# A change to a kernel

A Trainium2 kernel in raw Bass. Each change is traced through the code before it is run; then its result is given, and at the end why.

## The kernel

This version passes the check below. Parts that the changes do not touch are left out, as marked.

~~~python
from contextlib import ExitStack
import concourse.bass as bass
from concourse import mybir
P = 128
ALU = mybir.AluOpType
ACT = mybir.ActivationFunctionType
AX = mybir.AxisListType
BF16 = mybir.dt.bfloat16
F32 = mybir.dt.float32
I32 = mybir.dt.int32
ROUND = 1.5 * 2.0 ** 23
EPS = 1e-5
SQRT7 = 7.0 ** 0.5
LOG2E = 1.4426950408889634
LN2_HI, LN2_LO = 0.693145751953125, 1.42860677e-06
TWO_PI = (6.28125, 0.0019352436065673828, 6.3618434e-08)
HALF_PI = 1.5707963267948966
def adaln_ffn(nc, x, length, log_dt, C, log_A_real, A_imag, Dskip,
              w_gate, w_up, w_down, s_gate, s_up, s_down, out):
    B, H, L = x.shape
    N = log_A_real.shape[1]
    I = w_gate.shape[0]
    assert B * 2 == P and L == 4 * P and N * 2 == P and w_gate.shape[1] == L
    T = B * H // P
    KB = L // P
    IB = -(-I // P)
    IR = I - (IB - 1) * P
    HG = H // 2
    JB = 32
    JA = L // JB
    CH = [(0, 464), (464, 464), (928, I - 928)]
    NC = len(CH)
    IG = -(-IB // 2)
    SPLIT = 6
    IT_SPLIT = 6
    k_back = nc.dram_tensor("k_back", [H, L + P], F32, kind="Internal")
    with ExitStack() as ctx:
        def sb(name, shape, dt=F32):
            return ctx.enter_context(nc.sbuf_tensor(name, shape, dt))
        def psum(name):
            return ctx.enter_context(nc.psum_tensor(name, [P, 512], F32))
        def sem(name):
            return ctx.enter_context(nc.semaphore(name))
        gate_ps = [psum("gate_ps0"), psum("gate_ps1")]
        up_ps = [psum("up_ps0"), psum("up_ps1")]
        tr_act_ps = psum("tr_act_ps")
        tr_dve_ps = psum("tr_dve_ps")
        conv_ps = psum("conv_ps")
        down_ps = psum("down_ps")
        wt_ps = [up_ps[0], up_ps[1], gate_ps[0], gate_ps[1]]
        DOWN_ACT, DOWN_DVE = (0, 1, 3, 5), (2, 4)
        def down_bank(g):
            return conv_ps if g in DOWN_DVE else down_ps
        ident = sb("ident", [P, P])
        ident_bf = sb("ident_bf", [P, P], BF16)
        averaging = sb("averaging", [P, P])
        zeros = sb("zeros", [HG, P])
        round_col = sb("round_col", [P, 1])
        unround_col = sb("unround_col", [P, 1])
        steps = sb("steps", [P, L])
        par_in = sb("par_in", [HG, 5, 2, N])
# ... lines 62 to 80 left out
        cs = sb("cs", [P, 2, HG])
        c1 = sb("c1", [P, 2, HG])
        c2 = sb("c2", [P, 2, HG])
        f = sb("f", [P, 2, 2 * HG, JB + 1])
# ... lines 85 to 89 left out
        k_sb = sb("k_sb", [3 * 32, HG, JB])
        raw = [sb("raw_gate", [P, IB, L]), sb("raw_up", [P, IB, L]), sb("raw_down", [P, KB, I])]
        tern = [sb("tern_gate", [P, IB, L], BF16), sb("tern_up", [P, IB, L], BF16),
                sb("tern_down", [P, KB, I], BF16)]
        gate_t = sb("gate_t", [P, KB, I], BF16)
        up_t = sb("up_t", [P, KB, I], BF16)
        down_t = sb("down_t", [P, IB, L], BF16)
        wsum = sb("wsum", [P, 3, 2])
        weps = sb("weps", [P, 3])
        winv = sb("winv", [P, 3])
        scl = sb("scl", [P, 3])
        wscale = sb("wscale", [P, 3])
        wscale_dn = sb("wscale_dn", [P, 1])
        len_i = sb("len_i", [P, 1], I32)
        lens = sb("lens", [P, 1])
# ... lines 105 to 148 left out
        par_turned = sem("par_turned")
        par_copied = sem("par_copied")
        tables_ready = sem("tables_ready")
        k_summed = sem("k_summed")
        k_ready = sem("k_ready")
        w_summed = sem("w_summed")
        w_mean_ps = sem("w_mean_ps")
        winv_ready = sem("winv_ready")
        w_rounded = sem("w_rounded")
        w_tern = [sem(f"w_tern{m}") for m in range(2)]
        w_turned = sem("w_turned")
        w_copied = sem("w_copied")
        down_tern = [sem(f"down_tern{i}") for i in range(2)]
        down_turned = sem("down_turned")
        down_act_copied = sem("down_act_copied")
        down_dve_copied = sem("down_dve_copied")
        xt_turned = sem("xt_turned")
        xt_copied = sem("xt_copied")
        conv_done = sem("conv_done")
        y_masked = sem("y_masked")
        y_summed = sem("y_summed")
        yscale_ready = sem("yscale_ready")
# ... lines 171 to 184 left out
        def wait(eng, s, v):
            if not isinstance(v, int) or v > 0:
                eng.wait_ge(s, v)
        def weight_part(m, i):
            first, n = (SPLIT * P, I) if m == 2 else (SPLIT, IB)
            cut = slice(0, first) if i == 0 else slice(first, n)
            return (slice(None), slice(None), cut) if m == 2 else (slice(None), cut, slice(None))
        def rows(t, tile, half):
            return t[:, bass.ds(2 * tile + half, 1), :].rearrange("b h s -> b (h s)")
        FIRST, LOOP0, LOOP1, LAST = -2, 2, T - 2, T
        def iterations(eng, body, last=LAST):
            for m in range(0, LOOP0):
                body(m, m // 2, m % 2, m)
            with eng.Fori(LOOP0 // 2, LOOP1 // 2) as i:
                for p in range(2):
                    body(2 * i + p, i, p, None)
            for m in range(LOOP1, last + 1):
                body(m, m // 2, m % 2, m)
        def down_blocks(g):
            c, bank = 2 * g, down_bank(g)[:].bitcast(BF16)
            if c < IB - 1:
                return down_t[:, c:c + 2, :], bank.rearrange("p (c o) -> p c o", c=2)
            return down_t[0:IR, c, :], bank[0:IR, 0:L]
        PAR_LOADS, REST_LOADS = 5, 7
        K_EARLY = 4
        K_PARTS = [(0, 0, K_EARLY), (0, K_EARLY, HG), (1, 0, HG)]
        block = ctx.enter_context(nc.Block())
        @block.sync
        def _(sp):
# ... lines 214 to 219 left out
            def load_x(tile, j, p):
                for half in range(2):
                    sp.dma_start(x_in[p][half * B:(half + 1) * B, :], rows(x, tile, half)).then_inc(x_loaded[p], 16)
            def load_inner(m, w):
                full = w[0:(IB - 1) * P, :].rearrange("(c p) k -> p c k", p=P)
                sp.dma_start(raw[m][:, 0:SPLIT, :], full[:, 0:SPLIT, :]).then_inc(w_loaded[m][0], 16)
                sp.dma_start(raw[m][:, SPLIT:IB - 1, :], full[:, SPLIT:, :]).then_inc(w_loaded[m][1], 16)
                sp.dma_start(raw[m][0:IR, IB - 1, :], w[(IB - 1) * P:I, :]).then_inc(w_loaded[m][1], 16)
            load_inner(0, w_gate)
            load_inner(1, w_up)
# ... lines 230 to 232 left out
            for i in range(2):
                s = weight_part(2, i)
                sp.dma_start(raw[2][s], down_rows[s]).then_inc(w_loaded[2][i], 16)
            sp.wait_ge(zeros_ready, 1)
            for g in range(2):
                heads = k_back.ap()[g * HG:(g + 1) * HG]
                sp.dma_start(heads[:, L:L + P], zeros[:]).then_inc(k_zeroed, 16)
            def load_toep(tile, p):
                src = bass.AP(k_back, (2 * tile) * (L + P), [[1, P], [L + P, 2], [1, L]])
                sp.dma_start(toep[p][:], src).then_inc(toep_loaded[p], 16)
            def store_k(i):
                g, h0, h1 = K_PARTS[i]
                sp.wait_ge(k_ready, i + 1)
                dst = k_back.ap()[g * HG + h0:g * HG + h1, 0:L].rearrange("h (a b) -> a h b", b=JB)
                sp.dma_start(dst, k_sb[32 * i:32 * i + JA, h0:h1, :]).then_inc(k_stored[i], 16)
# ... lines 248 to 256 left out
            def body(m, j, p, k):
                n = m + 2
                if k is None or k < T - 2:
                    sp.wait_ge(xt_turned, n - 1)
                    load_x(n, j + 1, p)
                    sp.wait_ge(conv_done, n - 1)
                    load_toep(n, p)
                if k is None or k >= 2:
                    sp.wait_ge(out_ready, m - 1)
                    for half in range(2):
                        sp.dma_start(rows(out, m - 2, half), o_sb[p][half * B:(half + 1) * B, :]).then_inc(stored[p], 16)
                if k is None or k < T:
                    for half in range(2):
                        sp.dma_start(x_res[p][half * B:(half + 1) * B, :], rows(x, m, half)).then_inc(res_loaded[p], 16)
# ... lines 271 to 274 left out
        def _(pool):
            nc.gpsimd.memset(ident[:], 0.0).then_inc(pool_consts, 1)
            nc.gpsimd.iota(steps_i, pattern=[[1, L]], base=0, channel_multiplier=0).then_inc(pool_consts, 1)
            pool.wait_ge(pool_consts, 1)
            nc.gpsimd.affine_select(out=ident[:], in_=ident[:], compare_op=ALU.not_equal, fill=1.0, base=0,
                                    pattern=[[-1, P]], channel_multiplier=1).then_inc(pool_consts, 1)
            for dst, src in (
                (d_in[0:1], Dskip[0:HG].rearrange("(a h) -> a h", a=1)),
                (d_in[N:N + 1], Dskip[HG:H].rearrange("(a h) -> a h", a=1)),
                (len_i[0:B], length.rearrange("(b a) -> b a", a=1)),
                (len_i[B:P], length.rearrange("(b a) -> b a", a=1)),
                (scl[:, 0:1], bass.AP(s_gate.tensor, 0, [[0, P], [1, 1]])),
                (scl[:, 1:2], bass.AP(s_up.tensor, 0, [[0, P], [1, 1]])),
                (scl[:, 2:3], bass.AP(s_down.tensor, 0, [[0, P], [1, 1]])),
            ):
                pool.dma_start(dst, src).then_inc(rest_loaded, 16)
            def weight_round(m, i):
                pool.wait_ge(winv_ready, m + 1)
                s = weight_part(m, i)
                nc.gpsimd.tensor_scalar(raw[m][s], raw[m][s], winv[:, m:m + 1], ROUND,
                                        ALU.mult, ALU.add).then_inc(w_rounded, 1)
            def weight_unround(m, i):
                pool.wait_ge(w_rounded, 5)
                s = weight_part(m, i)
                nc.gpsimd.tensor_scalar(tern[m][s], raw[m][s], 1.0, -ROUND,
                                        ALU.mult, ALU.add).then_inc(down_tern[i], 1)
            weight_round(0, 0)
            steps_done = [0]
            def step(ins):
                ins.then_inc(pool_step, 1)
                steps_done[0] += 1
                pool.wait_ge(pool_step, steps_done[0])
            def both(a):
                return a.broadcast_to([P, 2, HG])
            tt = nc.gpsimd.tensor_tensor
            pool.wait_ge(cs_inputs, 1)
            w = f[:, :, 0:HG, 1]
            tt(c1[:], w, both(par[:, 2:3]), ALU.mult)
            step(tt(c2[:], w, both(par[:, 3:4]), ALU.mult))
            tt(cs[:, 0], c1[:, 0], c2[:, 1], ALU.subtract)
            step(tt(cs[:, 1], c1[:, 1], c2[:, 0], ALU.add))
            tt(c1[:], cs[:], both(avec[:, 0:1]), ALU.mult)
            step(tt(c2[:], cs[:], both(avec[:, 1:2]), ALU.mult))
            tt(cs[:, 0], c1[:, 0], c2[:, 1], ALU.add)
            step(tt(cs[:, 1], c1[:, 1], c2[:, 0], ALU.subtract))
            tt(cs[:], cs[:], both(inv_a2[:, 2:3]), ALU.mult).then_inc(cs_ready, 1)
            weight_round(0, 1)
            for i in range(2):
                weight_round(1, i)
            weight_round(2, 1)
            weight_unround(2, 1)
        @block.tensor
        def _(pe):
            pe.wait_ge(pool_consts, 3)
            pe.wait_ge(par_packed, 1)
            for i in range(5):
                mm = pe.transpose(tr_act_ps[:, i * HG:(i + 1) * HG],
                                  par_in[:, i].rearrange("h g n -> h (g n)"), ident[0:HG, 0:HG])
            mm.then_inc(par_turned, 1)
            def mean(m):
                pe.wait_ge(w_summed, 2 * (m + 1))
                wait(pe, winv_ready, m)
                for i in range(2):
                    mm = pe.matmul(down_ps[:, m:m + 1], averaging[:], wsum[:, m, i:i + 1],
                                   start=(i == 0), stop=(i == 1))
                mm.then_inc(w_mean_ps, 1)
            def xt(n, j, p):
                pe.wait_ge(x_loaded[p], 32 * (j + 1))
                wait(pe, xt_copied, n)
                wait(pe, it_act_copied, n - 2)
                for i in range(KB):
                    mm = pe.transpose(tr_act_ps[:, i * P:(i + 1) * P], x_in[p][:, i * P:(i + 1) * P], ident[:])
                mm.then_inc(xt_turned, 1)
            def conv(n, j, p):
                pe.wait_ge(xt_copied, n + 1)
                pe.wait_ge(toep_loaded[p], 16 * (j + 1))
                wait(pe, y_masked, n)
                for i in range(KB):
                    for half in range(2):
                        mm = pe.matmul(conv_ps[half * B:(half + 1) * B, 0:L - i * P],
                                       x_t[:, i, half * B:(half + 1) * B], toep[p][:, half, i * P:L],
                                       start=(i == 0), stop=(i == KB - 1))
                mm.then_inc(conv_done, 1)
            def qt(n):
                pe.wait_ge(y_quant, n + 1)
                wait(pe, q_copied, n)
                wait(pe, it_dve_copied, n - 1)
                for i in range(KB):
                    mm = pe.transpose(tr_dve_ps[:, i * P // 2:(i + 1) * P // 2].bitcast(BF16),
                                      y_q[:, i * P:(i + 1) * P], ident_bf[:])
                mm.then_inc(q_turned, 1)
            def turn_inner(m, g0, groups):
                for g in groups:
                    k = g0 + g
                    pe.wait_ge(w_tern[m], 1 if 2 * g + 2 <= SPLIT else 2)
                    wait(pe, w_copied, k - 3)
                    bank = wt_ps[k % 4][:].bitcast(BF16).rearrange("p (k c) -> p k c", k=KB)
                    for c in range(2 * g, min(2 * g + 2, IB)):
                        r = P if c < IB - 1 else IR
                        o = (c - 2 * g) * P
                        for i in range(KB):
                            mm = pe.transpose(bank[:, i, o:o + r], tern[m][0:r, c, i * P:(i + 1) * P],
                                              ident_bf[0:r, 0:r])
                    mm.then_inc(w_turned, 1)
            def turn_down(g):
                pe.wait_ge(down_tern[0 if 2 * g + 2 <= SPLIT else 1], 1)
                if g in DOWN_DVE:
                    pe.wait_ge(y_masked, 3)
                    wait(pe, down_dve_copied, DOWN_DVE.index(g))
                else:
                    wait(pe, down_act_copied, DOWN_ACT.index(g))
                bank = down_bank(g)[:].bitcast(BF16).rearrange("p (c o) -> p c o", c=2)
                for c in range(2 * g, min(2 * g + 2, IB)):
                    r = P if c < IB - 1 else IR
                    for i in range(KB):
                        mm = pe.transpose(bank[0:r, c - 2 * g, i * P:(i + 1) * P],
                                          tern[2][:, i, c * P:c * P + r], ident_bf[:])
                mm.then_inc(down_turned, 1)
            def keep_clock(n):
                for _ in range(n):
                    pe.matmul(conv_ps[:], ident_bf[:], steps[:, 0:L // 2].bitcast(BF16), start=True, stop=True)
            mean(0)
            pe.wait_ge(ident_ready, 1)
            pe.wait_ge(par_copied, 1)
            xt(0, 0, 0)
            mean(1)
            keep_clock(5)
            turn_inner(0, 0, range(3))
            pe.wait_ge(tables_ready, 1)
            def k_head(i, h):
                g = K_PARTS[i][0]
                one, rows_g = slice(g * N, g * N + 1), slice(g * N, (g + 1) * N)
                dst = tr_dve_ps[32 * i:32 * i + JA, h * JB:(h + 1) * JB]
                pe.matmul(dst, d_sel[one, :], d_row[one, h], start=True, stop=False)
                pe.matmul(dst, ka[rows_g, 0, h], kb1[rows_g, h], start=False, stop=False)
                return pe.matmul(dst, ka[rows_g, 1, h], f[rows_g, 1, h, 0:JB], start=False, stop=True)
# ... lines 411 to 413 left out
            for h in range(HG):
                k_head(2, h)
                if h >= K_EARLY:
                    mm = k_head(1, h)
            mm.then_inc(k_summed, 1)
            turn_inner(0, 0, range(3, IG))
            turn_inner(1, IG, range(0, 2))
            keep_clock(2)
            conv(0, 0, 0)
            xt(1, 0, 1)
            turn_inner(1, IG, range(2, IG))
            conv(1, 0, 1)
            pe.wait_ge(k_ready, 3)
            qt(0)
            pe.wait_ge(w_copied, 2 * IG)
            def products(m, p, c):
                c0, cn = CH[c]
                bank = (NC * p + c) % 2
                pe.wait_ge(q_copied, m + 1)
                wait(pe, relu_done, NC * m + c - 1)
                wait(pe, inter_ready, NC * m + c - 1)
                for i in range(KB):
                    pe.matmul(gate_ps[bank][:, 0:cn], q_t[p][:, i, :], gate_t[:, i, c0:c0 + cn],
                              start=(i == 0), stop=(i == KB - 1))
                    mm = pe.matmul(up_ps[bank][:, 0:cn], q_t[p][:, i, :], up_t[:, i, c0:c0 + cn],
                                   start=(i == 0), stop=(i == KB - 1))
                mm.then_inc(gu_done, 1)
            def turn_inter(m, k):
                pe.wait_ge(inter_quant, m)
                pe.wait_ge(xt_copied, m + 2 if k is None else min(k + 2, T))
                for c in range(IT_SPLIT):
                    mm = pe.transpose(tr_act_ps[:, c * P // 2:(c + 1) * P // 2].bitcast(BF16),
                                      inter_q[:, c * P:(c + 1) * P], ident_bf[:])
                mm.then_inc(it_turned, 1)
                pe.wait_ge(q_copied, m + 1 if k is None else min(k + 1, T))
                for c in range(IT_SPLIT, IB):
                    r = P if c < IB - 1 else IR
                    o = (c - IT_SPLIT) * P // 2
                    mm = pe.transpose(tr_dve_ps[0:r, o:o + P // 2].bitcast(BF16),
                                      inter_q[:, c * P:c * P + r], ident_bf[:])
                mm.then_inc(it_turned, 1)
            def down(m, k):
                pe.wait_ge(it_act_copied, m)
                if k == 1:
                    pe.wait_ge(down_act_copied, len(DOWN_ACT))
                    pe.wait_ge(down_dve_copied, len(DOWN_DVE))
                wait(pe, out_ready, m - 1)
                for c in range(IB):
                    if c == IT_SPLIT:
                        pe.wait_ge(it_dve_copied, m)
                    r = P if c < IB - 1 else IR
                    mm = pe.matmul(down_ps[:], i_t[0:r, c, :], down_t[0:r, c, :],
                                   start=(c == 0), stop=(c == IB - 1))
                mm.then_inc(down_done, 1)
            def body(m, j, p, k):
                if k is None or k < T:
                    products(m, p, 0)
                if k == 0:
                    mean(2)
                if k == 1:
                    turn_down(1)
                if k is None or k >= 1:
                    turn_inter(m, k)
                if k is None or k < T:
                    products(m, p, 1)
                    if k == 1:
                        turn_down(2)
                        turn_down(3)
                    products(m, p, 2)
                    if k == 1:
                        turn_down(4)
                        turn_down(5)
                if k is None or k < T - 2:
                    xt(m + 2, j + 1, p)
                if k is None or k >= 1:
                    down(m, k)
                if k is None or k < T - 1:
                    qt(m + 1)
                if k is None or k < T - 2:
                    conv(m + 2, j + 1, p)
                if k == 0:
                    turn_down(0)
            iterations(pe, body)
        @block.scalar
        def _(act):
            def part(tensors, m, i):
                return tensors[m][weight_part(m, i)]
            def weight_sum(m, i):
                act.wait_ge(w_loaded[m][i], 16 if m == 2 or i == 0 else 32)
                nc.scalar.activation(part(tern, m, i), part(raw, m, i), ACT.Abs,
                                     accum_out=wsum[:, m, i:i + 1]).then_inc(w_summed, 1)
            def weight_tern(m, i):
                act.wait_ge(w_rounded, 2 * m + i + 1)
                nc.scalar.activation(part(tern, m, i), part(raw, m, i), ACT.Sign,
                                     bias=unround_col[:]).then_inc(w_tern[m], 1)
            def down_copy(g):
                act.wait_ge(down_turned, g + 1)
                dst, src = down_blocks(g)
                nc.scalar.activation(dst, src, ACT.Sign).then_inc(down_act_copied, 1)
            def xt_copy(n):
                act.wait_ge(xt_turned, n + 1)
                nc.scalar.copy(x_t[:].rearrange("p k t -> p (k t)"), tr_act_ps[:]).then_inc(xt_copied, 1)
            def y_sum(n, p):
                act.wait_ge(y_masked, n + 1)
                nc.scalar.activation(y_r[:], y[:], ACT.Abs, accum_out=ysum[p][:]).then_inc(y_summed, 1)
            def y_round(n):
                act.wait_ge(yscale_ready, n + 1)
                nc.scalar.activation(y_r[:], y[:], ACT.Identity, bias=round_col[:],
                                     scale=yscale[:]).then_inc(y_rounded, 1)
            for g in range(2):
                act.dma_start(ldt_in[:, g:g + 1],
                              log_dt[g * HG:(g + 1) * HG].rearrange("(h a) -> h a", a=1)).then_inc(par_loaded, 16)
            act.wait_ge(dve_consts, 1)
            weight_sum(0, 0)
            weight_sum(0, 1)
            weight_sum(1, 0)
            weight_sum(1, 1)
            weight_tern(0, 0)
            weight_tern(0, 1)
            xt_copy(0)
            weight_tern(1, 0)
            weight_tern(1, 1)
            weight_sum(2, 0)
            xt_copy(1)
            y_sum(0, 0)
            y_round(0)
            weight_sum(2, 1)
            def body(m, j, p, k):
                def relu_square(c):
                    cn = CH[c][1]
                    bank = (NC * p + c) % 2
                    act.wait_ge(gu_done, NC * m + c + 1)
                    wait(act, inter_ready, NC * m + c - 1)
                    nc.scalar.activation(g2[bank][:, 0:cn], gate_ps[bank][:, 0:cn], ACT.Relu,
                                         scale=gu_scale[p][:, 0:1]).then_inc(relu_done, 1)
                    act.wait_ge(relu_done, NC * m + c + 1)
                    nc.scalar.activation(g2[bank][:, 0:cn], g2[bank][:, 0:cn],
                                         ACT.Square).then_inc(g2_ready, 1)
                if k is None or k < T:
                    act.wait_ge(yscale_ready, m + 1)
                    relu_square(0)
                if k == 1:
                    down_copy(1)
                if k is None or k < T - 1:
                    y_sum(m + 1, 1 - p)
                if k is None or k >= 1:
                    act.wait_ge(it_turned, 2 * m - 1)
                    nc.scalar.copy(i_t[:, 0:IT_SPLIT, :].rearrange("p c t -> p (c t)"),
                                   tr_act_ps[:, 0:IT_SPLIT * P // 2].bitcast(BF16)).then_inc(it_act_copied, 1)
                if k is None or k < T:
                    relu_square(1)
                if k is None or k < T - 1:
                    y_round(m + 1)
                if k == 1:
                    down_copy(3)
                if k is None or k < T:
                    relu_square(2)
                if k == 1:
                    down_copy(5)
                if k is None or k < T - 2:
                    xt_copy(m + 2)
                if k == 0:
                    down_copy(0)
            iterations(act, body)
        @block.vector
        def _(dve):
            v = nc.vector
            count = [0]
            def mark(ins):
                ins.then_inc(dve_step, 1)
                count[0] += 1
                return count[0]
            def after(n):
                dve.wait_ge(dve_step, n)
            def step(ins):
                after(mark(ins))
            v.memset(f[:, :, :, 0], 0.0)
            v.memset(round_col[:], ROUND)
            v.memset(unround_col[:], -ROUND)
            for m in range(2):
                v.memset(raw[m][IR:P, IB - 1, :], 0.0)
            v.memset(averaging[:], 1.0 / (I * L)).then_inc(dve_consts, 1)
            v.memset(zeros[:], 0.0).then_inc(zeros_ready, 1)
            v.memset(d_sel[:, 0:JA - 1], 0.0)
            v.memset(d_sel[:, JA - 1:JA], 1.0)
            v.memset(d_row[:], 0.0)
            dve.wait_ge(pool_consts, 3)
            v.tensor_copy(steps[:], steps_i)
            v.tensor_copy(ident_bf[:], ident[:]).then_inc(ident_ready, 1)
            dve.wait_ge(par_loaded, 16 * PAR_LOADS)
            v.tensor_copy(par_in[:, 2], c_in[:, :, :, 0])
            v.tensor_copy(par_in[:, 3], c_in[:, :, :, 1])
            v.tensor_copy(par_in[:, 4], ldt_in[:].rearrange("h (g a) -> h g a", a=1).broadcast_to([HG, 2, N])
                          ).then_inc(par_packed, 1)
            dve.wait_ge(par_turned, 1)
            v.tensor_copy(par[:].rearrange("p i h -> p (i h)"), tr_act_ps[:, 0:5 * HG]).then_inc(par_copied, 1)
            dve.wait_ge(par_copied, 1)
            FACT = [1.0]
            for d in range(1, 8):
# ... lines 613 to 615 left out
            k, r, q, i, s = two
            step(v.tensor_scalar(k, arg, LOG2E, ROUND, ALU.mult, ALU.add))
            step(v.tensor_scalar(k, k, ROUND, -127.0, ALU.subtract, ALU.max))
            step(v.scalar_tensor_tensor(out=r, in0=k, scalar=-LN2_HI, in1=arg, op0=ALU.mult, op1=ALU.add))
            n = mark(v.scalar_tensor_tensor(out=r, in0=k, scalar=-LN2_LO, in1=r, op0=ALU.mult, op1=ALU.add))
            ni = mark(v.tensor_scalar(i, k, 128.0, 127.0, ALU.min, ALU.add))
            after(n)
            n = mark(v.tensor_scalar(q, r, 1.0 / FACT[7], None, ALU.mult))
# ... lines 624 to 687 left out
            for d in range(6, 0, -1):
# ... lines 689 to 697 left out
                elif d == 2:
                    after(e)
                    v.tensor_tensor(em[:], em[:], eq[:], ALU.add)
                    e = mark(v.tensor_tensor(inv_a2[:, 2], inv_a2[:, 0], inv_a2[:, 1], ALU.add))
                else:
                    after(e)
                    e = mark(v.tensor_scalar(inv_a2[:, 2], inv_a2[:, 2], 0.5, None, ALU.mult))
# ... lines 705 to 717 left out
            v.scalar_tensor_tensor(out=f[:, 1, :, 1], in0=em[:], scalar=1.0, in1=tz[:, 1],
                                   op0=ALU.add, op1=ALU.mult).then_inc(cs_inputs, 1)
            dve.wait_ge(cs_inputs, 1)
            def double(k, n, heads):
                fr, fi = f[:, 0, 0:heads, 1:n + 1], f[:, 1, 0:heads, 1:n + 1]
# ... lines 723 to 728 left out
                after(n1)
                n2 = mark(v.tensor_tensor(ts[0], ts[0], ts[1], ALU.subtract))
                v.tensor_tensor(f[:, 1, 0:heads, k + 1:k + n + 1], ts[2], ts[3], ALU.add)
                after(n2)
                step(v.tensor_tensor(f[:, 0, 0:heads, k + 1:k + n + 1], ts[0], fr, ALU.add))
            def weight_mean(m, step=step):
                dve.wait_ge(w_mean_ps, m + 1)
                v.tensor_copy(wscale[:, m:m + 1], down_ps[:, m:m + 1])
                step(v.tensor_scalar(weps[:, m:m + 1], down_ps[:, m:m + 1], EPS, None, ALU.add))
                v.reciprocal(winv[:, m:m + 1], weps[:, m:m + 1]).then_inc(winv_ready, 1)
            k = 1
            while k < JB:
                double(k, k, 2 * HG if k < JA else HG)
                k *= 2
                if k == 8:
                    weight_mean(0)
                if k == JB:
                    weight_mean(1)
            dve.wait_ge(cs_ready, 1)
            csr, csi = (cs[:, c].rearrange("p (h a) -> p h a", a=1).broadcast_to([P, HG, JA]) for c in range(2))
            ar, ai = f[:, 0, HG:2 * HG, 0:JA], f[:, 1, HG:2 * HG, 0:JA]
# ... lines 750 to 753 left out
            v.tensor_tensor(ts[3], ai, csr, ALU.mult)
            dve.wait_ge(rest_loaded, 16 * REST_LOADS)
            for g in range(2):
                v.tensor_copy(d_row[g * N:g * N + 1, :, 0], d_in[g * N:g * N + 1, :])
            step(v.tensor_scalar(kb1[:], f[:, 0, 0:HG, 0:JB], 1.0, None, ALU.add))
            v.tensor_tensor(ka[:, 0, :, ::-1], ts[0], ts[1], ALU.subtract)
            v.scalar_tensor_tensor(out=ka[:, 1, :, ::-1], in0=ts[2], scalar=-1.0, in1=ts[3],
                                   op0=ALU.mult, op1=ALU.subtract).then_inc(tables_ready, 1)
            def weight_copy(m, g):
                k = m * IG + g
                dve.wait_ge(w_turned, k + 1)
                c0, c1 = 2 * g * P, min((2 * g + 2) * P, I)
                bank = wt_ps[k % 4][:].bitcast(BF16).rearrange("p (k c) -> p k c", k=KB)
                v.tensor_copy((gate_t, up_t)[m][:, :, c0:c1], bank[:, :, 0:c1 - c0]).then_inc(w_copied, 1)
            def down_copy(g):
                dve.wait_ge(down_turned, g + 1)
                dst, src = down_blocks(g)
                v.tensor_scalar(dst, src, -1.0, 1.0, ALU.max, ALU.min).then_inc(down_dve_copied, 1)
            def y_mask(n):
                dve.wait_ge(conv_done, n + 1)
                v.scalar_tensor_tensor(out=y[:], in0=steps[:], scalar=lens[:], in1=conv_ps[:, ::-1],
                                       op0=ALU.is_lt, op1=ALU.mult).then_inc(y_masked, 1)
            def y_scale(n, p, step):
                dve.wait_ge(y_summed, n + 1)
                v.tensor_scalar(beta[p][:], ysum[p][:], 1.0 / L, None, ALU.mult)
                step(v.tensor_scalar(ybe[:], ysum[p][:], 1.0 / L, EPS, ALU.mult, ALU.add))
                step(v.reciprocal(yinv[:], ybe[:]))
                v.tensor_scalar(gu_scale[p][:], wscale[:, 0:2], beta[p][:], None, ALU.mult)
                v.tensor_scalar(yscale[:], yinv[:], SQRT7, None, ALU.mult).then_inc(yscale_ready, 1)
            def y_quantise(n):
                dve.wait_ge(y_rounded, n + 1)
                v.tensor_scalar(y_q[:], y_r[:], ROUND, -8.0, ALU.subtract, ALU.max).then_inc(y_quant, 1)
            def q_copy(n, p):
                dve.wait_ge(q_turned, n + 1)
                v.tensor_scalar(q_t[p][:].rearrange("p k t -> p (k t)"), tr_dve_ps[:, 0:L // 2].bitcast(BF16),
                                7.0, None, ALU.min).then_inc(q_copied, 1)
            def k_copy(i):
                g, h0, h1 = K_PARTS[i]
                dve.wait_ge(k_summed, min(i, 1) + 1)
                rows_i = slice(32 * i, 32 * i + JA)
                bank = tr_dve_ps[rows_i, :].rearrange("a (h b) -> a h b", b=JB)
                v.tensor_copy(k_sb[rows_i, h0:h1, :], bank[:, h0:h1, ::-1]).then_inc(k_ready, 1)
            weight_copy(0, 0)
            weight_copy(0, 1)
            k_copy(0)
            weight_copy(0, 2)
            v.tensor_copy(lens[:], len_i[:])
            step(v.tensor_tensor(wscale[:, 0:2], wscale[:, 0:2], scl[:, 0:2], ALU.mult))
            k_copy(1)
            k_copy(2)
            for g in range(3, IG):
                weight_copy(0, g)
            for g in range(2):
                weight_copy(1, g)
            y_mask(0)
            weight_copy(1, 2)
            y_scale(0, 0, step)
            weight_copy(1, 3)
            weight_copy(1, 4)
            y_quantise(0)
            weight_copy(1, 5)
            q_copy(0, 0)
            y_mask(1)
            STEPS = 7
            BEFORE = [count[0]]
            def body(m, j, p, k):
                done = [0]
                def step(ins):
                    ins.then_inc(dve_step, 1)
                    done[0] += 1
                    dve.wait_ge(dve_step, BEFORE[0] + done[0] if k is not None
                                else BEFORE[0] + STEPS * (m - LOOP0) + done[0])
                def gated(c):
                    c0, cn = CH[c]
                    bank = (NC * p + c) % 2
                    dve.wait_ge(g2_ready, NC * m + c + 1)
                    v.scalar_tensor_tensor(out=inter[:, c0:c0 + cn], in0=up_ps[bank][:, 0:cn],
                                           scalar=gu_scale[p][:, 1:2], in1=g2[bank][:, 0:cn],
                                           op0=ALU.mult, op1=ALU.mult).then_inc(inter_ready, 1)
                    dve.wait_ge(inter_ready, NC * m + c + 1)
                    return v.tensor_reduce(imax[:, c:c + 1], inter[:, c0:c0 + cn], AX.X, ALU.max,
                                           apply_absolute_value=True)
                if k == 0:
                    weight_mean(2, step)
                    dve.wait_ge(winv_ready, 3)
                    v.scalar_tensor_tensor(out=wscale_dn[:], in0=wscale[:, 2:3], scalar=1.0 / 127.0,
                                           in1=scl[:, 2:3], op0=ALU.mult, op1=ALU.mult)
                    s = weight_part(2, 0)
                    step(v.tensor_scalar(raw[2][s], raw[2][s], winv[:, 2:3], ROUND, ALU.mult, ALU.add))
                if k is None or 1 <= k < T:
                    dve.wait_ge(inter_quant, m)
                if k is None or k < T:
                    gated(0)
                if k is None or k < T - 1:
                    y_scale(m + 1, 1 - p, step)
                if k is None or k >= 1:
                    dve.wait_ge(it_turned, 2 * m)
                    nb = IB - 1 - IT_SPLIT
                    v.tensor_copy(i_t[:, IT_SPLIT:IB - 1, :].rearrange("p c t -> p (c t)"),
                                  tr_dve_ps[:, 0:nb * P // 2].bitcast(BF16))
                    v.tensor_copy(i_t[0:IR, IB - 1, :], tr_dve_ps[0:IR, nb * P // 2:(nb + 1) * P // 2].bitcast(BF16)
                                  ).then_inc(it_dve_copied, 1)
                if k is None or k < T:
                    gated(1)
                if k == 1:
                    down_copy(2)
                if k is None or k < T - 1:
                    y_quantise(m + 1)
                if k == 0:
                    v.tensor_scalar(tern[2][s], raw[2][s], ROUND, None, ALU.subtract).then_inc(down_tern[0], 1)
                if k is None or k < T:
                    step(gated(2))
                if k == 1:
                    down_copy(4)
                if k is None or k < T - 1:
                    q_copy(m + 1, 1 - p)
                if k is None or k < T:
                    step(v.tensor_reduce(gamma[:], imax[:], AX.X, ALU.max))
                    v.tensor_scalar(oscale[p][:], gamma[:], wscale_dn[:], None, ALU.mult)
                    step(v.tensor_scalar(gam127[:], gamma[:], EPS, 1.0 / 127.0, ALU.add, ALU.mult))
                    step(v.reciprocal(iscale[:], gam127[:]))
                    step(v.tensor_scalar(inter[:], inter[:], iscale[:], ROUND, ALU.mult, ALU.add))
                    v.tensor_scalar(inter_q[:], inter[:], ROUND, None, ALU.subtract).then_inc(inter_quant, 1)
                if k is None or k >= 1:
                    dve.wait_ge(down_done, m)
                    half = (m - 1) // 2 if k is not None else (j - 1 + p)
                    dve.wait_ge(res_loaded[1 - p], 32 * (half + 1))
                    if k is None or half > 0:
                        dve.wait_ge(stored[1 - p], 32 * half)
                    v.scalar_tensor_tensor(out=o_sb[1 - p][:], in0=down_ps[:], scalar=oscale[1 - p][:],
                                           in1=x_res[1 - p][:], op0=ALU.mult, op1=ALU.add).then_inc(out_ready, 1)
                if k is None or k < T - 2:
                    y_mask(m + 2)
                if k is not None:
                    BEFORE[0] += done[0]
                else:
                    assert done[0] == STEPS, done
                    if p == 1:
                        BEFORE[0] += STEPS * (LOOP1 - LOOP0)
            iterations(dve, body)
_INS = ['x', 'itok_B_8_3872', 'L0_cond_log_dt', 'L0_cond_C', 'L0_cond_log_A_real', 'L0_cond_A_imag', 'L0_cond_D',
        'L0_ffn_w_gate', 'L0_ffn_w_up', 'L0_ffn_w_down', 'L0_ffn_s_gate', 'L0_ffn_s_up', 'L0_ffn_s_down']
_OUTS = [((64, 32, 512), 'float32')]
def kernel(**inputs):
# ... lines 898 to 903 left out
    for name in _INS:
        a = _np.ascontiguousarray(inputs[name])
        arrays[f"in_{name}_dram"] = a
        args.append(nc.dram_tensor(f"in_{name}_dram", a.shape, _mybir.dt.from_np(a.dtype), kind="ExternalInput").ap())
    for i, (shape, dtype) in enumerate(_OUTS):
        dt = _mybir.dt.from_np(_np.dtype(dtype))
        args.append(nc.dram_tensor(f"out_{i}_dram", shape, dt, kind="ExternalOutput").ap())
# ... lines 911 to 914 left out
~~~

## The check

Each version is built for the chip and then run in the instruction-level simulator with its race detector on. The run must end, and the outputs must be finite and agree with the reference within bounds. A version can fail by a data race, a semaphore race, a deadlock, NaN or inf, wrong values, a read of memory that it has not written, or a refusal by the build. The simulator fills memory that was never written with NaN and refuses most reads of bytes that still belong to an earlier tile.

## Change 1, to the kernel above

~~~diff
--- before.py
+++ after.py
@@ -48,7 +48,7 @@
         conv_ps = psum("conv_ps")
         down_ps = psum("down_ps")
         wt_ps = [up_ps[0], up_ps[1], gate_ps[0], gate_ps[1]]
-        DOWN_ACT, DOWN_DVE = (0, 1, 3, 5), (2, 4)
+        DOWN_ACT, DOWN_DVE = (0, 2, 4, 5), (1, 3)
         def down_bank(g):
             return conv_ps if g in DOWN_DVE else down_ps
         ident = sb("ident", [P, P])
@@ -321,8 +321,8 @@
             weight_round(0, 1)
             for i in range(2):
                 weight_round(1, i)
-            weight_round(2, 1)
-            weight_unround(2, 1)
+            weight_round(2, 0)
+            weight_unround(2, 0)
         @block.tensor
         def _(pe):
             pe.wait_ge(pool_consts, 3)
@@ -379,7 +379,7 @@
             def turn_down(g):
                 pe.wait_ge(down_tern[0 if 2 * g + 2 <= SPLIT else 1], 1)
                 if g in DOWN_DVE:
-                    pe.wait_ge(y_masked, 3)
+                    pe.wait_ge(y_masked, 2)
                     wait(pe, down_dve_copied, DOWN_DVE.index(g))
                 else:
                     wait(pe, down_act_copied, DOWN_ACT.index(g))
@@ -420,6 +420,7 @@
             turn_inner(1, IG, range(0, 2))
             keep_clock(2)
             conv(0, 0, 0)
+            mean(2)
             xt(1, 0, 1)
             turn_inner(1, IG, range(2, IG))
             conv(1, 0, 1)
@@ -468,31 +469,32 @@
             def body(m, j, p, k):
                 if k is None or k < T:
                     products(m, p, 0)
-                if k == 0:
-                    mean(2)
-                if k == 1:
-                    turn_down(1)
                 if k is None or k >= 1:
                     turn_inter(m, k)
+                if k == 0:
+                    turn_down(0)
                 if k is None or k < T:
                     products(m, p, 1)
-                    if k == 1:
+                    if k == 0:
+                        turn_down(1)
+                    products(m, p, 2)
+                    if k == 0:
                         turn_down(2)
-                        turn_down(3)
-                    products(m, p, 2)
-                    if k == 1:
-                        turn_down(4)
-                        turn_down(5)
                 if k is None or k < T - 2:
                     xt(m + 2, j + 1, p)
+                if k == 0:
+                    turn_down(3)
                 if k is None or k >= 1:
                     down(m, k)
                 if k is None or k < T - 1:
                     qt(m + 1)
+                if k == 0:
+                    turn_down(4)
+                    pe.wait_ge(down_dve_copied, 2)
                 if k is None or k < T - 2:
                     conv(m + 2, j + 1, p)
                 if k == 0:
-                    turn_down(0)
+                    turn_down(5)
             iterations(pe, body)
         @block.scalar
         def _(act):
@@ -532,12 +534,11 @@
             weight_tern(0, 1)
             xt_copy(0)
             weight_tern(1, 0)
-            weight_tern(1, 1)
             weight_sum(2, 0)
+            weight_sum(2, 1)
             xt_copy(1)
             y_sum(0, 0)
             y_round(0)
-            weight_sum(2, 1)
             def body(m, j, p, k):
                 def relu_square(c):
                     cn = CH[c][1]
@@ -549,13 +550,15 @@
                     act.wait_ge(relu_done, NC * m + c + 1)
                     nc.scalar.activation(g2[bank][:, 0:cn], g2[bank][:, 0:cn],
                                          ACT.Square).then_inc(g2_ready, 1)
+                if k == 1:
+                    down_copy(5)
                 if k is None or k < T:
                     act.wait_ge(yscale_ready, m + 1)
                     relu_square(0)
-                if k == 1:
-                    down_copy(1)
                 if k is None or k < T - 1:
                     y_sum(m + 1, 1 - p)
+                if k == 0:
+                    down_copy(0)
                 if k is None or k >= 1:
                     act.wait_ge(it_turned, 2 * m - 1)
                     nc.scalar.copy(i_t[:, 0:IT_SPLIT, :].rearrange("p c t -> p (c t)"),
@@ -564,16 +567,14 @@
                     relu_square(1)
                 if k is None or k < T - 1:
                     y_round(m + 1)
-                if k == 1:
-                    down_copy(3)
                 if k is None or k < T:
                     relu_square(2)
-                if k == 1:
-                    down_copy(5)
+                if k == 0:
+                    down_copy(2)
                 if k is None or k < T - 2:
                     xt_copy(m + 2)
                 if k == 0:
-                    down_copy(0)
+                    down_copy(4)
             iterations(act, body)
         @block.vector
         def _(dve):
@@ -764,7 +765,8 @@
                 dve.wait_ge(w_turned, k + 1)
                 c0, c1 = 2 * g * P, min((2 * g + 2) * P, I)
                 bank = wt_ps[k % 4][:].bitcast(BF16).rearrange("p (k c) -> p k c", k=KB)
-                v.tensor_copy((gate_t, up_t)[m][:, :, c0:c1], bank[:, :, 0:c1 - c0]).then_inc(w_copied, 1)
+                v.tensor_scalar((gate_t, up_t)[m][:, :, c0:c1], bank[:, :, 0:c1 - c0], 1.0, None,
+                                ALU.min).then_inc(w_copied, 1)
             def down_copy(g):
                 dve.wait_ge(down_turned, g + 1)
                 dst, src = down_blocks(g)
@@ -801,11 +803,18 @@
             step(v.tensor_tensor(wscale[:, 0:2], wscale[:, 0:2], scl[:, 0:2], ALU.mult))
             k_copy(1)
             k_copy(2)
+            dve.wait_ge(w_rounded, 4)
+            s = weight_part(1, 1)
+            v.tensor_scalar(tern[1][s], raw[1][s], ROUND, -1.0, ALU.subtract, ALU.max).then_inc(w_tern[1], 1)
             for g in range(3, IG):
                 weight_copy(0, g)
             for g in range(2):
                 weight_copy(1, g)
             y_mask(0)
+            weight_mean(2)
+            dve.wait_ge(winv_ready, 3)
+            v.scalar_tensor_tensor(out=wscale_dn[:], in0=wscale[:, 2:3], scalar=1.0 / 127.0,
+                                   in1=scl[:, 2:3], op0=ALU.mult, op1=ALU.mult)
             weight_copy(1, 2)
             y_scale(0, 0, step)
             weight_copy(1, 3)
@@ -814,6 +823,9 @@
             weight_copy(1, 5)
             q_copy(0, 0)
             y_mask(1)
+            s = weight_part(2, 1)
+            step(v.tensor_scalar(raw[2][s], raw[2][s], winv[:, 2:3], ROUND, ALU.mult, ALU.add))
+            v.tensor_scalar(tern[2][s], raw[2][s], ROUND, None, ALU.subtract).then_inc(down_tern[1], 1)
             STEPS = 7
             BEFORE = [count[0]]
             def body(m, j, p, k):
@@ -833,13 +845,6 @@
                     dve.wait_ge(inter_ready, NC * m + c + 1)
                     return v.tensor_reduce(imax[:, c:c + 1], inter[:, c0:c0 + cn], AX.X, ALU.max,
                                            apply_absolute_value=True)
-                if k == 0:
-                    weight_mean(2, step)
-                    dve.wait_ge(winv_ready, 3)
-                    v.scalar_tensor_tensor(out=wscale_dn[:], in0=wscale[:, 2:3], scalar=1.0 / 127.0,
-                                           in1=scl[:, 2:3], op0=ALU.mult, op1=ALU.mult)
-                    s = weight_part(2, 0)
-                    step(v.tensor_scalar(raw[2][s], raw[2][s], winv[:, 2:3], ROUND, ALU.mult, ALU.add))
                 if k is None or 1 <= k < T:
                     dve.wait_ge(inter_quant, m)
                 if k is None or k < T:
@@ -855,16 +860,14 @@
                                   ).then_inc(it_dve_copied, 1)
                 if k is None or k < T:
                     gated(1)
-                if k == 1:
-                    down_copy(2)
+                if k == 0:
+                    down_copy(1)
                 if k is None or k < T - 1:
                     y_quantise(m + 1)
                 if k == 0:
-                    v.tensor_scalar(tern[2][s], raw[2][s], ROUND, None, ALU.subtract).then_inc(down_tern[0], 1)
+                    down_copy(3)
                 if k is None or k < T:
                     step(gated(2))
-                if k == 1:
-                    down_copy(4)
                 if k is None or k < T - 1:
                     q_copy(m + 1, 1 - p)
                 if k is None or k < T:
~~~

### Trace

1. Hunks in order.
- `DOWN_ACT, DOWN_DVE = (0, 2, 4, 5), (1, 3)`: banks `down_ps` and `conv_ps` for the down-weight transposes.
- Pool: `weight_round(2, 0)` and `weight_unround(2, 0)` replace part 1; `raw[2]`, `tern[2]`, `down_tern[0]`.
- `turn_down`: `y_masked` wait 3 becomes 2.
- PE prologue: `mean(2)` after `conv(0, 0, 0)`; `down_ps`, `w_mean_ps`.
- PE body: all six `turn_down` move to k = 0, plus `pe.wait_ge(down_dve_copied, 2)` before `conv`.
- ACT prologue: `weight_tern(1, 1)` removed, `weight_sum(2, 1)` earlier; `w_tern[1]`, `w_summed`.
- ACT body: `down_copy(0)`, `(2)`, `(4)` at k = 0 and `(5)` at k = 1.
- DVE `weight_copy`: `tensor_scalar` with `ALU.min` 1.0.
- DVE prologue: a part (1,1) write of `tern[1]` incrementing `w_tern[1]`; `weight_mean(2)`, `wscale_dn`; round and unround of (2,1), incrementing `down_tern[1]`.
- DVE body: the k = 0 weight block is removed; `down_copy(1)` and `(3)` are at k = 0.

2. Sizes. T = 64*32/128 = 16 and KB = 4. The code treats group 5 as the single last chunk (`c < IB - 1` is false at c = 10), so IB = 11 and IG = 6. Groups 0 to 2 use weight part 0, since 2g+2 <= 6, and groups 3 to 5 use part 1.

3. Pool part (2,0). `weight_round` waits `winv_ready` 3. That count follows `mean(2)`, which waits `w_summed` 6, hence both `weight_sum(2, i)` and the loads behind them. `w_rounded` reaches 5 with (0,0), (0,1), (1,0), (1,1), (2,0), so `pool.wait_ge(w_rounded, 5)` is met by exactly the intended round. The earlier Abs output into `tern[2]` is ordered by the same chain.

4. `mean(2)` in the prologue. Can it block? ACT reaches `weight_sum(2, 1)` after `xt_copy(0)` and `weight_tern(1, 0)`. These need `xt_turned` 1 (PE, earlier) and `w_rounded` 3 (Pool, needing `winv_ready` 2). Neither waits on a later PE instruction. `wait(pe, winv_ready, 2)` protects the earlier reads of `down_ps`. The next writer, `turn_down(0)`, waits `down_tern[0]`, which lies behind `winv_ready` 3 and so behind the DVE reads.

5. DVE step counts. `weight_mean(2)` uses the outer `step`, and the (2,1) round also counts before `BEFORE = [count[0]]`. At k = 0 the body now takes 2 + 1 + 4 = 7 steps, and `BEFORE[0] += done[0]` keeps agreement. The loop's `STEPS = 7` is unchanged. `wscale_dn` reads `scl`, covered by the earlier `rest_loaded` wait.

6. k = 0 ordering of the down transposes. `turn_down(0)` fills `down_ps`; ACT `down_copy(0)` follows `y_sum(1)`, which needs `y_masked` 2 from the prologue. `turn_down(1)` fills `conv_ps` once `y_mask(1)` has read it (`y_masked` 2). `turn_down(2)` needs `down_act_copied` 1. `turn_down(3)` needs `down_dve_copied` 1, given by DVE after `gated(1)`; that needs ACT `relu_square(1)`, which follows `down_copy(0)`. `qt(1)` needs `y_quant` 2, issued before DVE `down_copy(3)`.

7. Continuing, `turn_down(4)` needs `down_act_copied` 2, from ACT after `relu_square(2)`. `conv(2)` comes after `down_dve_copied` 2, so `conv_ps` is free, and its `xt_copied` 3 comes from ACT after `down_copy(2)`. `turn_down(5)` needs `down_act_copied` 3, from `down_copy(4)` after `xt_copy(2)`. ACT k = 1 begins with `down_copy(5)`, waiting `down_turned` 6. `down(1)` waits 4 and 2. No cycle appears.

8. Values. Gate and up parts from Sign pass through min 1.0 unchanged. Part (1,1) is clamped below at -1 and above in `weight_copy`. Down groups use Sign or max/min. The arithmetic stays ternary. `tensor_scalar` with a PSUM bf16 input and an SBUF output is a legal VectorE form: the Trainium skill's PSUM page allows VectorE reads of any dtype.

9. `w_tern[1]`. Formerly ACT alone incremented it, through `weight_tern(1, 0)` then `weight_tern(1, 1)`, so count 1 meant part 0. Now ACT increments for part 0, and DVE increments with `v.tensor_scalar(tern[1][s], raw[1][s], ROUND, -1.0, ...).then_inc(w_tern[1], 1)` for part 1. PE waits `pe.wait_ge(w_tern[m], 1 if 2 * g + 2 <= SPLIT else 2)`. Is the DVE increment forced after the ACT one?

10. DVE gets there after `weight_copy(0, 2)`, `k_copy(2)` and `dve.wait_ge(w_rounded, 4)`. `weight_copy(0, 0..2)` needs `w_turned` 3, hence only `w_tern[0]` 1. `k_copy(2)` needs `k_summed` 2, which PE issues before its wait for `w_tern[0]` 2. `w_rounded` 4 comes from Pool, which needs only `winv_ready` 2 and never waits on ACT's Sign instructions. ACT meanwhile must do `weight_tern(0, 1)`, `xt_copy(0)` and `weight_tern(1, 0)`. No edge from `weight_tern(1, 0)` reaches the DVE instruction.

11. PE side, m = 1, g = 0, k = 6: it waits `w_tern[1]` 1 and `w_copied` 3, then transposes `tern[1][0:r, c, ...]` for c = 0, 1, which is part 0. If DVE's increment arrives first, the wait is met with part 0 still holding the Abs result. At g = 1, k = 7, `w_copied` 4 needs `weight_copy(0, 3)`, which DVE issues after its part 1 write, so the count of 1 may well be DVE's there. PE waits on `xt_copied` only later, in `conv(0)`, and `xt_copy(0)` precedes `weight_tern(1, 0)` on ACT anyway. Nothing else guards part 0. The Trainium skill's architecture overview says engines run in parallel and synchronize only through semaphores, so no other order exists.

12. Do the two `down_tern` semaphores share this fault? `down_tern[0]` is Pool's alone and `down_tern[1]` DVE's alone, one increment each, so they are clean. For g = 3 to 5 of m = 1 the wait is 2, needing both engines, which also closes.

13. Weighing. Bank reuse, step counts and the k = 0 chain hold. The fault is the shared `w_tern[1]`: a wait for 1 that unordered increments from two engines can meet. It occurs in the prologue, ahead of every moved down transpose. A schedule with ACT first would give right values, while the reverse would leave stale data under PE's read. The expected report is a semaphore race, with a data race on `tern[1]` as its companion.

Verdict before the run: it fails with a semaphore race (chance of passing: 7 in 100).

### Result

The version failed with a semaphore race.

~~~text
SemaphoreRace: PE (I-452) waits for semaphore $139 w_tern1 >= 1, which can be met by Activation (I-1129) (incremented it to 1) and also by DVE (I-1545) (incremented it to 2): on hardware the wait may pass after either.
~~~

## Trying a fix

Steps 9 to 11 found it: PE (I-452) waits for w_tern1 >= 1, meant for Activation (I-1129), which can follow DVE (I-1545). A repair must order DVE's increment after the Activation one; a DVE wait does so and keeps the split.

~~~diff
--- before.py
+++ after.py
@@ -805,4 +805,5 @@
             k_copy(2)
             dve.wait_ge(w_rounded, 4)
+            dve.wait_ge(w_tern[1], 1)
             s = weight_part(1, 1)
             v.tensor_scalar(tern[1][s], raw[1][s], ROUND, -1.0, ALU.subtract, ALU.max).then_inc(w_tern[1], 1)
~~~

Only `weight_tern(1, 0)` can now supply count 1, and the DVE increment to 2 is ordered after it. The new risk is a deadlock, but ACT reaches `weight_tern(1, 0)` on `xt_turned` 1 and `w_rounded` 3, and neither depends on the waiting DVE instruction or a later one. Counts, bank reuse and the moved down transposes close when recounted. A fault hidden behind this first report remains possible, but none is seen. Chance of passing: 91 in 100.

The patched version passed the check.

The pass bears out that ordering the DVE increment after ACT's removes the reported race; the patched version was not run on a chip. The wait cures the fault with more order than the data needs: DVE writes part 1 of `tern[1]` and reads nothing of part 0. That write, and the weight copies behind it, can no longer run ahead of `weight_tern(1, 0)`. A semaphore per part would mend it without that order. So the try's "must" is too strict: the fault can also be mended with separate semaphores, or by ordering DVE's increment after the PE wait itself.

## Why change 1 failed

The message gives the rule: a wait that increments from two engines can meet "may pass after either", so its count names no producer unless the increment that the wait does not count is ordered after the counted one or after the wait itself. In the passing kernel ACT alone raised this count, part 0 before part 1, and the Trainium skill's PSUM page calls its queue strict FIFO. A chip would be harmed on the other order: PE could transpose part 0 while it still holds Abs values. Not run.

The trace in hindsight. Steps 9 to 11 decided it.

Step 10 is false in "needs only `winv_ready` 2": before `weight_round(0, 1)` Pool also waits for `cs_inputs` 1 and its own `pool_step` counts. None of these waits is on ACT's Sign, so the finding stands.

Step 11 is false in "Nothing else guards part 0" for group 2: PE reaches it after the moved `mean(2)`, which waits for `w_summed` 6, and ACT issues `weight_sum(2, 1)` after `weight_tern(1, 0)`. Groups 0 and 1 come before that wait and stay unguarded, so I-452 is likely the wait of one of them. Step 1 is also loose in "all six": `turn_down(0)` was already at k = 0 and only moved within it.

Step 2 infers IB = 11; I is not printed. Step 10 also leans on printed lines around omitted PE lines 411 to 413. Step 13's companion data race is not in the message; that reading order was not run. The patched version keeps the `mean(2)` and k = 0 moves, so its pass settles the doubts of steps 4 to 7 for the simulator.

To carry over. When one of two increments of a shared semaphore moves to another engine, check every wait for the lower count: it no longer says which producer finished unless the increment that it does not count is ordered after the counted one or after the wait itself.
